# Redistributing the high/low splitting of the GELU output among ScalarE, VectorE and GpSimd with per-batch tables

A Trainium2 kernel in raw Bass, reviewed for correctness before it was run.

## The reference

~~~python
import numpy as np
import jax
import jax.numpy as jnp
def _softmax(x, axis=-1):
    return jax.nn.softmax(x, axis=axis)
def _gelu(x):
    return jax.nn.gelu(x, approximate=True)
def _silu(x):
    return jax.nn.silu(x)
def _sigmoid(x):
    return jax.nn.sigmoid(x)
def _layernorm(x, axis=-1, eps=1e-05):
    m = jnp.mean(x, axis=axis, keepdims=True)
    v = jnp.var(x, axis=axis, keepdims=True)
    return (x - m) / jnp.sqrt(v + eps)
def _scatter_add(tgt, idx, src, axis=0):
    return tgt.at[idx].add(src)
def _segment_sum(src, seg, n):
    return jax.ops.segment_sum(src, seg, n)
kernel_name = 'mk_audio_tower_d1_tok_audfeat512_r4_345cf1'
def setup_inputs(seed: int=0):
    np.random.seed(seed)
    _w = jnp.asarray
    def _rec_inputs():
        import jax
        import jax.numpy as jnp
        _rk = jax.random.key(seed)
        x = -6.41493e-05 + 1.00002 * jax.random.normal(jax.random.fold_in(_rk, 1), (8, 750, 80), jnp.float32)
        return x
    x = _rec_inputs()
    def _L0_tok_setup():
        import jax, jax.numpy as jnp
        import numpy as np
        CTX = np.array([-2, -1, 0, 1, 2])
        STRIDE = 1
        EPS = 1e-05
        key = jax.random.key(seed)
        k1, k2, k3 = jax.random.split(key, 3)
        B, L, D = (64, 500, 80)
        O, K = (128, D * len(CTX))
        x = jax.random.normal(k1, (B, L, D), dtype=jnp.float32)
        W = jax.random.normal(k2, (O, K), dtype=jnp.float32) * (1.0 / np.sqrt(K))
        b = jax.random.normal(k3, (O,), dtype=jnp.float32) * 0.01
        gamma = jnp.ones((O,), dtype=jnp.float32)
        beta = jnp.zeros((O,), dtype=jnp.float32)
        return {'x': x, 'W': W, 'b': b, 'gamma': gamma, 'beta': beta}
    _L0_tok_all = _L0_tok_setup()
    _L0_tok_in = {k: v for k, v in _L0_tok_all.items() if k in ('W', 'b', 'gamma', 'beta')}
    del _L0_tok_all
    def _L0_attn_setup():
        import jax, jax.numpy as jnp
        import numpy as np
        key = jax.random.key(seed)
        x = jax.random.normal(key, (4, 1024, 128), dtype=jnp.float32)
        return {'x': x}
    _L0_attn_all = _L0_attn_setup()
    _L0_attn_in = {k: v for k, v in _L0_attn_all.items() if k in ()}
    del _L0_attn_all
    def _L0_ffn_setup():
        import jax, jax.numpy as jnp
        import numpy as np
        def _haar_dwt2(x):
            a = x[:, ::2, ::2]
            b = x[:, ::2, 1::2]
            c = x[:, 1::2, ::2]
            d = x[:, 1::2, 1::2]
            ll = (a + b + c + d) * 0.5
            lh = (a + b - c - d) * 0.5
            hl = (a - b + c - d) * 0.5
            hh = (a - b - c + d) * 0.5
            return (ll, lh, hl, hh)
        def _haar_idwt2(ll, lh, hl, hh):
            a = (ll + lh + hl + hh) * 0.5
            b = (ll + lh - hl - hh) * 0.5
            c = (ll - lh + hl - hh) * 0.5
            d = (ll - lh - hl + hh) * 0.5
            B, H2, W2 = ll.shape
            out = jnp.zeros((B, 2 * H2, 2 * W2), ll.dtype)
            out = out.at[:, ::2, ::2].set(a)
            out = out.at[:, ::2, 1::2].set(b)
            out = out.at[:, 1::2, ::2].set(c)
            out = out.at[:, 1::2, 1::2].set(d)
            return out
        def _interp_linear_last(x, m):
            n = x.shape[-1]
            pos = jnp.linspace(0.0, 1.0, m, dtype=x.dtype) * (n - 1)
            i0 = jnp.clip(jnp.floor(pos).astype(jnp.int32), 0, n - 2)
            w = pos - i0.astype(x.dtype)
            return x[..., i0] * (1.0 - w) + x[..., i0 + 1] * w
        key = jax.random.key(seed)
        k0, k1, k2 = jax.random.split(key, 3)
        b, f, c, hidden = (128, 64, 128, 512)
        x = jax.random.normal(k0, (b, f, c), dtype=jnp.float32)
        fc1_w = jax.random.normal(k1, (hidden, c), dtype=jnp.float32) * 0.02
        fc1_b = jnp.zeros((hidden,), dtype=jnp.float32)
        fc2_w = jax.random.normal(k2, (c // 2, hidden), dtype=jnp.float32) * 0.02
        fc2_b = jnp.zeros((c // 2,), dtype=jnp.float32)
        return {'x': x, 'fc1_w': fc1_w, 'fc1_b': fc1_b, 'fc2_w': fc2_w, 'fc2_b': fc2_b}
    _L0_ffn_all = _L0_ffn_setup()
    _L0_ffn_in = {k: v for k, v in _L0_ffn_all.items() if k in ('fc1_w', 'fc1_b', 'fc2_w', 'fc2_b')}
    del _L0_ffn_all
    return {'x': x, 'L0_tok_W': _L0_tok_in['W'], 'L0_tok_b': _L0_tok_in['b'], 'L0_tok_gamma': _L0_tok_in['gamma'], 'L0_tok_beta': _L0_tok_in['beta'], 'L0_ffn_fc1_w': _L0_ffn_in['fc1_w'], 'L0_ffn_fc1_b': _L0_ffn_in['fc1_b'], 'L0_ffn_fc2_w': _L0_ffn_in['fc2_w'], 'L0_ffn_fc2_b': _L0_ffn_in['fc2_b']}
def reference(x, L0_tok_W, L0_tok_b, L0_tok_gamma, L0_tok_beta, L0_ffn_fc1_w, L0_ffn_fc1_b, L0_ffn_fc2_w, L0_ffn_fc2_b):
    import jax
    import jax.numpy as jnp
    def _L0_tok_ref(x, W, b, gamma, beta):
        import jax, jax.numpy as jnp
        import numpy as np
        CTX = np.array([-2, -1, 0, 1, 2])
        STRIDE = 1
        EPS = 1e-05
        B, L, D = x.shape
        ctx = jnp.asarray(CTX)
        vi = jnp.arange(-int(CTX.min()), L - int(CTX.max()), STRIDE)
        idx = vi[:, None] + ctx[None, :]
        g = x[:, idx, :]
        g = g.reshape(B, vi.shape[0], -1)
        y = jnp.einsum('blk,ok->blo', g, W) + b
        y = jax.nn.relu(y)
        mean = jnp.mean(y, axis=(0, 1))
        var = jnp.var(y, axis=(0, 1))
        return (y - mean) * jax.lax.rsqrt(var + EPS) * gamma + beta
    def _L0_attn_ref(x):
        import jax, jax.numpy as jnp
        import numpy as np
        raw_weights = jnp.einsum('btk,bsk->bts', x, x)
        weights = jax.nn.softmax(raw_weights, axis=2)
        y = jnp.einsum('bts,bsk->btk', weights, x)
        return y
    def _L0_ffn_ref(x, fc1_w, fc1_b, fc2_w, fc2_b):
        import jax, jax.numpy as jnp
        import numpy as np
        def _haar_dwt2(x):
            a = x[:, ::2, ::2]
            b = x[:, ::2, 1::2]
            c = x[:, 1::2, ::2]
            d = x[:, 1::2, 1::2]
            ll = (a + b + c + d) * 0.5
            lh = (a + b - c - d) * 0.5
            hl = (a - b + c - d) * 0.5
            hh = (a - b - c + d) * 0.5
            return (ll, lh, hl, hh)
        def _haar_idwt2(ll, lh, hl, hh):
            a = (ll + lh + hl + hh) * 0.5
            b = (ll + lh - hl - hh) * 0.5
            c = (ll - lh + hl - hh) * 0.5
            d = (ll - lh - hl + hh) * 0.5
            B, H2, W2 = ll.shape
            out = jnp.zeros((B, 2 * H2, 2 * W2), ll.dtype)
            out = out.at[:, ::2, ::2].set(a)
            out = out.at[:, ::2, 1::2].set(b)
            out = out.at[:, 1::2, ::2].set(c)
            out = out.at[:, 1::2, 1::2].set(d)
            return out
        def _interp_linear_last(x, m):
            n = x.shape[-1]
            pos = jnp.linspace(0.0, 1.0, m, dtype=x.dtype) * (n - 1)
            i0 = jnp.clip(jnp.floor(pos).astype(jnp.int32), 0, n - 2)
            w = pos - i0.astype(x.dtype)
            return x[..., i0] * (1.0 - w) + x[..., i0 + 1] * w
        b, f, c = x.shape
        ll, lh, hl, hh = _haar_dwt2(x)
        ll_up = _interp_linear_last(ll, c)
        h = jax.nn.gelu(jnp.einsum('bfc,hc->bfh', ll_up, fc1_w) + fc1_b, approximate=False)
        ll_new = jnp.einsum('bfh,oh->bfo', h, fc2_w) + fc2_b
        return _haar_idwt2(ll_new, lh, hl, hh)
    h = _L0_tok_ref(x, L0_tok_W, L0_tok_b, L0_tok_gamma, L0_tok_beta)
    h = h + _L0_attn_ref(_layernorm(h, axis=-1))
    h = h + _L0_ffn_ref(_layernorm(h, axis=-1), L0_ffn_fc1_w, L0_ffn_fc1_b, L0_ffn_fc2_w, L0_ffn_fc2_b)
    return h
_drawn_inputs = setup_inputs
def setup_inputs(seed=0):
    import zlib
    import numpy as np
    out = dict(_drawn_inputs(seed))
    spreads = {'L0_tok_gamma': (1.0, 0.2),
     'L0_tok_beta': (0.0, 0.1),
     'L0_ffn_fc1_b': (0.0, 0.8),
     'L0_ffn_fc2_b': (0.0, 0.425)}
    factors = {'L0_tok_b': 8.0, 'L0_ffn_fc1_w': 7.437, 'L0_ffn_fc2_w': 6.547}
    for name, (base, spread) in spreads.items():
        noise = np.random.default_rng([zlib.crc32(name.encode()), seed]).standard_normal(out[name].shape)
        drawn = base * np.exp(spread * noise) if base else spread * noise
        out[name] = jnp.asarray(drawn.astype(out[name].dtype))
    for name, factor in factors.items():
        out[name] = (out[name] * factor).astype(out[name].dtype)
    return out
~~~

## The kernel before

This version passed the check below.

Parts that the change does not touch are left out, as marked.

~~~python
import concourse.bass as bass
from concourse import mybir
from contextlib import ExitStack
FP32 = mybir.dt.float32
F32R = mybir.dt.float32r
FP16 = mybir.dt.float16
ALU = mybir.AluOpType
ACT = mybir.ActivationFunctionType
B, L, D = 8, 750, 80
TAPS = 5
C = 128
HID = 512
T = L - (TAPS - 1)
NP = T // 2
P = 128
EPS = 1e-5
NB = -(-NP // P)
NT = 2 * NB
ROWS = [min(P, NP - P * j) for j in range(NB)]
NPE = NP + 1
TPAD = NP + P * NB
ZW = 2 * NPE + P
PF = 2 * D
PB = PF - P
SPAN = 3
NPX = L // 2
XROWS = [min(P, NPX - P * j) for j in range(NB)]
XW = P + SPAN * PB
WPAD = D + P + SPAN * PF
X_DMAS = 5
KC = HID // P
CH = C // 2
RSQRT_STEPS = 10
LN_STEPS = 5 + RSQRT_STEPS
WARM_START = 9
WARM_NORM, WARM_Z = 6, 20
WHOLE = 2
SHIFT = -64.0
def tower_kernel(nc, x, tok_w, tok_b, tok_gamma, tok_beta, fc1_w, fc1_b, fc2_w, fc2_b, consts, out):
    ctx = ExitStack()
    with ctx:
        def sb(name, shape, dt=FP32):
            return ctx.enter_context(nc.sbuf_tensor(name, shape, dt))
        def ps(name, shape, dt=FP32):
            return ctx.enter_context(nc.psum_tensor(name, shape, dt))
        def sem(name):
            return ctx.enter_context(nc.semaphore(name))
        warm = sb("warm", [P, 512], FP16)
        cst = sb("cst", [P, 2 * P])
        interp2, dup = cst[:, 0:P], cst[:, P:2 * P]
        ident = sb("ident", [P, P])[:, :]
        ident16 = sb("ident16", [P, P], FP16)
        wpad = sb("wpad", [P, WPAD])
        wb = sb("wb", [P, 2, SPAN, PB])
        bias_c = sb("bias_c", [P, 1])
        gamma_c = sb("gamma_c", [P, 1])
        beta_c = sb("beta_c", [P, 1])
        fc1_rows = sb("fc1_rows", [P, KC, C])
        fc1_bias = sb("fc1_bias", [P, KC])
        fc2_rows = sb("fc2_rows", [CH, HID])
        fc2_bias = sb("fc2_bias", [P, 1])
# ... lines 62 to 66 left out
        fc1_lo = sb("fc1_lo", [P, HID], F32R)
        fc2_hl = sb("fc2_hl", [P, KC, 2, CH], F32R)
        xin = [sb(f"xin{u}", [P, NB, XW]) for u in range(2)]
        xa_hi = [sb(f"xa_hi{u}", [P, NPX + 1], F32R) for u in range(2)]
# ... lines 71 to 129 left out
        ll_ps = bank67[:, 0, 0:NPE]
        f_ps = bank03
        u_ps = bank67
        d_ps = bank45
# ... lines 134 to 172 left out
        ln_step = sem("ln_step")
        z_ok, z_hi_ok, z_lo_ok = sem("z_ok"), sem("z_hi_ok"), sem("z_lo_ok")
        z_tr = sem("z_tr")
        zt_hi_ok, zt_lo_ok = sem("zt_hi_ok"), sem("zt_lo_ok")
        s_mm = sem("s_mm")
        e_ok = sem("e_ok")
        o_mm = sem("o_mm")
        rden_ok, h2_ok, n_ok = sem("rden_ok"), sem("h2_ok"), sem("n_ok")
        q_ok, ll2_ok, ll_hi_ok, ll_lo_ok = sem("q_ok"), sem("ll2_ok"), sem("ll_hi_ok"), sem("ll_lo_ok")
        r_ok = sem("r_ok")
        ll_tr = sem("ll_tr")
        ll_t_ok = sem("ll_t_ok")
        ll_last_ok = sem("ll_last_ok")
        f_mm = sem("f_mm")
        g_ok = sem("g_ok")
        g_hi_dve, g_hi_act = sem("g_hi_dve"), sem("g_hi_act")
        g_lo_dve, g_lo_pool = sem("g_lo_dve"), sem("g_lo_pool")
        u_mm, u_ok, d_mm, o_ok = sem("u_mm"), sem("u_ok"), sem("d_mm"), sem("o_ok")
        block = ctx.enter_context(nc.Block())
        x_v = x.rearrange("b (p two) d -> b p (two d)", two=2)
        out_v = out.rearrange("b (p two) c -> b p (two c)", two=2)
        FULL = P * (NB - 1)
        def tile_cols(i):
            return (i // NB) * NP + (i % NB) * P
        def split_count(b, k):
            return (KC - 1) * b + k + 1 + (1 if b > WHOLE else 0)
        def last_count(b):
            return b + 1 if b < WHOLE else b
        @block.sync
        def _(sp):
            def load_x(b, u):
                sp.dma_start(xin[u][:, 0:NB - 1, 0:PF], x_v[b, 0:FULL, :].rearrange("(j p) n -> p j n", p=P))\
                  .then_inc(x_in[u], 16)
                sp.dma_start(xin[u][0:XROWS[-1], NB - 1, 0:PF], x_v[b, FULL:NPX, :]).then_inc(x_in[u], 16)
                for s in range(1, SPAN):
                    sp.dma_start(xin[u][:, 0:NB - 1, P + s * PB:P + (s + 1) * PB],
                                 x_v[b, s:s + FULL, P:PF].rearrange("(j p) n -> p j n", p=P)).then_inc(x_in[u], 16)
                at = x_v[b, FULL + 1:FULL + 2, P:PF].offset
                sp.dma_start(xin[u][0:ROWS[-1], NB - 1, PF:XW].rearrange("p (s n) -> p s n", n=PB),
                             bass.AP(tensor=x.tensor, offset=at, ap=[[PF, ROWS[-1]], [PF, SPAN - 1], [1, PB]]))\
                  .then_inc(x_in[u], 16)
            load_x(0, 0)
            load_x(1, 1)
            sp.dma_start(bias_c[:, :], tok_b.rearrange("(p a) -> p a", a=1)).then_inc(bias_in, 16)
            sp.wait_ge(x_tr, 1)
            load_x(2, 0)
            sp.dma_start(cst[:, :], consts[:, 0:2 * P]).then_inc(cst_in, 16)
            sp.dma_start(fc1_rows[:, :, :], fc1_w.rearrange("(k p) c -> p k c", p=P)).then_inc(fc_in, 16)
            sp.dma_start(fc2_rows[:, :], fc2_w).then_inc(fc_in, 16)
            sp.wait_ge(x_tr, 2)
            load_x(3, 1)
            for col, src in ((gamma_c, tok_gamma), (beta_c, tok_beta)):
                sp.dma_start(col[:, :], src.rearrange("(p a) -> p a", a=1)).then_inc(col_in, 16)
            for k in range(KC):
                sp.dma_start(fc1_bias[:, k:k + 1], fc1_b[P * k:P * k + P].rearrange("(p a) -> p a", a=1))\
                  .then_inc(col_in, 16)
            sp.dma_start(fc2_bias[0:CH, :], fc2_b.rearrange("(p a) -> p a", a=1)).then_inc(col_in, 16)
# ... lines 230 to 249 left out
        def _(pool):
            pool.memset(shift_c[:, :], SHIFT).then_inc(cleared, 1)
            pool.memset(minus_half[:, :], -0.5)
            pool.memset(wpad[:, 0:D], 0.0)
            pool.memset(wpad[:, D + TAPS * D:], 0.0).then_inc(cleared, 1)
            for u in range(2):
                pool.memset(xa_hi[u][:, NPX:NPX + 1].bitcast(FP32), 0.0)
                pool.memset(xa_lo[u][:, NPX:NPX + 1].bitcast(FP32), 0.0)
                pool.memset(xb_hi[u][:, NP:NPE].bitcast(FP32), 0.0)
                pool.memset(xb_lo[u][:, NP:NPE].bitcast(FP32), 0.0)
            pool.memset(y[:, B * T:], 0.0)
            pool.memset(zt_hi[:, 2 * NPE:], 0.0)
            pool.memset(zt_lo[:, 2 * NPE:], 0.0)
            pool.memset(e[:, :, T:], 1.0)
            pool.memset(u_sb[0][:, NPE:], 0.0)
            pool.memset(u_sb[1][:, NPE:], 0.0).then_inc(r_ok, 1)
            for u in range(2):
                pool.memset(z[u][:, :, C:C + 1], 1.0).then_inc(cleared, 1)
            pool.wait_ge(bn_step, 2)
            pool.tensor_tensor(bn_rstd[:, :], bn_var[:, :], minus_half[:, 0:1], ALU.pow).then_inc(bn_rstd_ok, 1)
            pool.wait_ge(folded_ok, 1)
            pool.tensor_tensor(fc2_hl[:, :, 1, :], fc2_raw.rearrange("p (k c) -> p k c", c=CH),
                               fc2_hl[:, :, 0, :].bitcast(FP32), ALU.subtract)
            pool.tensor_tensor(fc1_lo[:, :], fc1_raw, fc1_hi[:, :].bitcast(FP32), ALU.subtract)\
                .then_inc(fold_ok, 1)
            pool.wait_ge(ln0_step, 4)
            pool.tensor_tensor(ln_rstd[:, NT:], ln_var[:, NT:], minus_half[:, :], ALU.pow).then_inc(rstd0_ok, 1)
            def residual(b):
                pool.wait_ge(n_ok, b + 1)
                pool.tensor_tensor(r[:, b, :, :, :].rearrange("p j t c -> p t j c"),
                                   h2[:, :, :].rearrange("p (t j) c -> p t j c", t=2),
                                   n[:, :, :].rearrange("p (t j) c -> p t j c", t=2), ALU.add).then_inc(r_ok, 1)
            with pool.Fori(0, B - 1) as b:
                residual(b)
            def split_g(b, u):
                if not (isinstance(b, int) and b < 2):
                    pool.wait_ge(u_mm, b - 1)
                for k in range(KC if b == WHOLE else KC - 1):
                    pool.wait_ge(g_hi_act, split_count(b, k))
                    pool.tensor_tensor(g_lo[u][:, k, :], g[u][:, k, :],
                                       g_hi[u][:, k, :].bitcast(FP32), ALU.subtract).then_inc(g_lo_pool, 1)
            for b in range(B):
                split_g(b, b % 2)
                if b == 4:
                    residual(B - 1)
        @block.tensor
        def _(pe):
            def keep_warm(products):
                for _ in range(products):
                    nc.tensor.matmul(warm_ps, warm[:, 0:P], warm[:, :], start=True, stop=True)
            def transpose_w(par):
                off = D * (1 - par)
                for s in range(SPAN):
                    nc.tensor.transpose(wt_ps[:, par, s, :], wpad[:, off + PF * s:off + PF * s + P], ident)
                if par == 0:
                    pe.wait_ge(wb_ok, 1)
                nc.tensor.transpose(wt_ps[0:SPAN * PB, par, SPAN, :],
                                    wb[:, par, :, :].rearrange("p s n -> p (s n)"), ident).then_inc(wt_tr, 1)
            def transpose_x(b, u, turn):
                pe.wait_ge(x_in[u], 16 * X_DMAS * (turn + 1))
                if not (isinstance(b, int) and b == 0):
                    pe.wait_ge(x_lo_ok, b)
                for j in range(NB):
                    last = nc.tensor.transpose(xa_ps[:, P * j:P * j + XROWS[j]], xin[u][0:XROWS[j], j, 0:P],
                                               ident[0:XROWS[j], 0:XROWS[j]])
                if isinstance(b, int) and b == 0:
                    last.then_inc(xa0_tr, 1)
                for j in range(NB):
# ... lines 318 to 320 left out
            def context_products(b, u):
                for par in range(2):
                    if not (isinstance(b, int) and b == 0):
                        pe.wait_ge(y_ok, 2 * b - 1 + par)
                    k = 0
                    for w, (xa, xb), ready in ((w_hi, (xa_hi, xb_hi), x_hi_ok), (w_hi, (xa_lo, xb_lo), x_lo_ok),
                                               (w_lo, (xa_hi, xb_hi), None)):
                        first = isinstance(b, int) and b == 0 and par == 0 and k == 0
                        if par == 0 and ready is not None and not first:
                            pe.wait_ge(ready, b + 1)
                        if ready is None and isinstance(b, int) and b == 0:
                            pe.wait_ge(w_lo_ok, par + 1)
                        for s in range(SPAN + 1):
                            if s < SPAN:
                                lhs, rhs = w[:, par, s, :], xa[u][:, s:s + NPE]
                            else:
                                if first:
                                    pe.wait_ge(x_hi_ok, 1)
# ... lines 339 to 344 left out
                    last.then_inc(y_mm, 1)
                    if par == 0 and isinstance(b, int) and b == 0:
                        transpose_x(1, 1, 0)
                        pe.wait_ge(w_hi_ok, 2)
# ... lines 349 to 374 left out
            pe.wait_ge(fct_ok, 1)
            nc.tensor.matmul(fold_ps, interp2, fc1_t[:, :], start=True, stop=True).then_inc(fold_mm, 1)
            def start_attention():
                pe.wait_ge(y_ok, 2 * B)
                keep_warm(WARM_NORM)
                pe.wait_ge(x_lo_ok, B)
                for par in range(2):
# ... lines 382 to 385 left out
                    for j in range(NB):
                        at = par * NP + P * j
                        last = nc.tensor.transpose(h0_ps[:, par, j, :], h_ch[:, at:at + P], ident)
                    last.then_inc(h_even_tr if par == 0 else h_tr, 1)
                keep_warm(WARM_Z)
                pe.wait_ge(ident16_ok, 1)
                pe.wait_ge(h_ok, 1)
                pe.wait_ge(folded_ok, 1)
                for part, zs in enumerate((z_hi, z_lo)):
                    for par in range(2):
                        if part == 0:
                            pe.wait_ge(z_hi_ok if par == 0 else z_hi_odd_ok, 1)
                        else:
                            pe.wait_ge(z_lo_even_ok if par == 0 else z_lo_ok, 1)
                        for j in range(NB):
                            rows = min(P, NPE - P * j)
                            last = nc.tensor.transpose(zt0_ps[part][par][:, P * j:P * j + rows],
                                                       zs[0:rows, NB * par + j, :],
                                                       ident16[0:rows, 0:rows])
                        last.then_inc(z_even_tr if par == 0 else z_tr, 1)
            def transpose_h(b):
                pe.wait_ge(h_ch_ok, b + 1)
# ... lines 408 to 435 left out
            def scores(b, i):
                at = (i // NB) * NPE + (i % NB) * P
                if not (isinstance(b, int) and b == 0 and i < 2):
                    pe.wait_ge(e_ok, NT * b + i - 1)
                for par in range(2):
                    cols = slice(par * NPE, par * NPE + NP)
                    dst = s_ps[:, i % 2, par, 0:NP]
                    nc.tensor.matmul(dst, zt_hi[:, at:at + P], zt_hi[:, cols], start=True, stop=False)
                    nc.tensor.matmul(dst, zt_hi[:, at:at + P], zt_lo[:, cols], start=False, stop=False)
                    last = nc.tensor.matmul(dst, zt_lo[:, at:at + P], zt_hi[:, cols], start=False, stop=True)
                last.then_inc(s_mm, 1)
            def attend(b, zu, i):
                par, j = i // NB, i % NB
                if j == 0:
                    if isinstance(b, int) and b == 0:
                        pe.wait_ge(y_ok, 2 * B)
                    else:
                        pe.wait_ge(h2_ok, 2 * b - 1 + par)
                for k in range(NT):
# ... lines 455 to 458 left out
                                            e[0:rows, k, tile_cols(i):tile_cols(i) + P],
                                            z[zu][0:rows, k, :], start=(k == 0), stop=(k == NT - 1))
                if j == NB - 1:
                    last.then_inc(o_mm, 1)
            def hidden(b):
                if b == B - 1:
                    pe.wait_ge(ll_last_ok, 1)
                else:
                    pe.wait_ge(ll_t_ok, b + 2)
                for k in range(KC):
                    if isinstance(b, int) and b == 0:
                        pe.wait_ge(e_ok, B * NT)
                    else:
                        pe.wait_ge(g_ok, KC * b - (KC - 1) + k)
                    rhs = ll_t[:, b, :]
                    nc.tensor.matmul(f_ps[:, k, 0:NPE], fc1_hi[:, P * k:P * k + P], rhs, start=True, stop=False)
                    nc.tensor.matmul(f_ps[:, k, 0:NPE], fc1_lo[:, P * k:P * k + P], rhs, start=False, stop=True)\
                      .then_inc(f_mm, 1)
            def project(b, u):
                if isinstance(b, int) and b < 2:
                    pe.wait_ge(ll_t_ok, B)
                else:
                    pe.wait_ge(u_ok, b - 1)
                for k in range(KC):
                    if k == KC - 1 and b != WHOLE:
                        pe.wait_ge(g_hi_dve, last_count(b))
                    else:
                        pe.wait_ge(g_hi_act, split_count(b, k))
                    lhs = fc2_hl[:, k, :, :].rearrange("p a c -> p (a c)")
                    nc.tensor.matmul(u_ps[:, u, 0:NPE], lhs, g_hi[u][:, k, :], start=(k == 0), stop=False)
                    if k == KC - 1 and b != WHOLE:
                        pe.wait_ge(g_lo_dve, last_count(b))
                    else:
                        pe.wait_ge(g_lo_pool, split_count(b, k))
                    last = nc.tensor.matmul(u_ps[:, u, 0:NPE], lhs, g_lo[u][:, k, :], start=False, stop=(k == KC - 1))
                last.then_inc(u_mm, 1)
            def attention(b, u, first=False, last=False):
                pe.wait_ge(zt_hi_ok, b + 1)
                pe.wait_ge(zt_lo_ok, b + 1)
                scores(b, 0)
                scores(b, 1)
                if not last:
                    transpose_h(b + 1)
                for i in range(2, NT):
                    scores(b, i)
                attend(b, u, 0)
                attend(b, u, 1)
                if last:
                    pe.wait_ge(fold_ok, 1)
                    hidden(0)
                attend(b, u, 2)
                if last:
                    transpose_ll(b - 1, ll_ps)
                attend(b, u, 3)
                if last:
                    hidden(1)
                else:
                    pe.wait_ge(h_ok, b + 2)
                    transpose_z(b + 1)
                attend(b, u, 4)
                if last:
                    project(0, 0)
                    hidden(2)
                elif not first:
                    pe.wait_ge(zt_hi_ok, b + 2)
                    transpose_ll(b - 1, ll_ps)
                attend(b, u, 5)
            start_attention()
            attention(0, 0, first=True)
            with pe.Fori(0, B // 2 - 1) as i:
                attention(2 * i + 1, 1)
                attention(2 * i + 2, 0)
            attention(B - 1, 1, last=True)
            def spread(b, u):
                pe.wait_ge(u_ok, b + 1)
                if isinstance(b, int) and b == 0:
                    pe.wait_ge(h2_ok, 2 * B)
                elif b > 1:
                    pe.wait_ge(o_ok, b - 1)
                for j in range(NB):
                    last = nc.tensor.matmul(d_ps[:, u, C * j:C * j + C], u_sb[u][:, P * j:P * j + P], dup,
                                            start=True, stop=True)
                last.then_inc(d_mm, 1)
            project(1, 1)
# ... lines 543 to 565 left out
        def _(act):
# ... lines 567 to 569 left out
            nc.scalar.activation(table_c[:, :], shift_c[:, :], ACT.Exp)
            nc.scalar.activation(ln_off[:, 0:1], shift_c[:, :], ACT.Copy).then_inc(ll_t_ok, 1)
            def weights_hi(par):
                act.wait_ge(wt_tr, par + 1)
# ... lines 574 to 576 left out
            def frames_hi(b, u):
                if isinstance(b, int) and b == 0:
                    act.wait_ge(xa0_tr, 1)
                    nc.scalar.activation(xa_hi[u][:, 0:NPX], xa_ps, ACT.Copy).then_inc(xa0_hi_ok, 1)
                    act.wait_ge(x_tr, 1)
                else:
# ... lines 583 to 585 left out
                    nc.scalar.activation(xa_hi[u][:, 0:NPX], xa_ps, ACT.Copy)
                nc.scalar.activation(xb_hi[u][:, 0:NP], xb_ps, ACT.Copy).then_inc(x_hi_ok, 1)
            def relu(b):
                for par in range(2):
                    act.wait_ge(y_mm, 2 * b + par + 1)
                    nc.scalar.activation(y[:, bass.ds(b * T + par * NP, NP)], y_ps[:, par, 0:NP], ACT.Relu,
                                         bias=bias_c[:, :]).then_inc(y_ok, 1)
            weights_hi(0)
            frames_hi(0, 0)
# ... lines 595 to 603 left out
            relu(B - 1)
            nc.scalar.activation(ident16[:, :], ident, ACT.Copy).then_inc(ident16_ok, 1)
            act.wait_ge(col_in, 16 * (3 + KC))
            act.wait_ge(fct_tr, 1)
            nc.scalar.activation(fc1_t[:, :], fc1t_ps, ACT.Copy).then_inc(fct_ok, 1)
            nc.scalar.activation(fc2_hl[:, :, 0, :], fc2t_ps.rearrange("p (k c) -> p k c", c=CH), ACT.Copy)
            nc.scalar.activation(fc2_raw, fc2t_ps, ACT.Copy)
            def normalise_channels(b):
                act.wait_ge(h_tr, b)
                nc.scalar.activation(h_ch[:, :], y[:, bass.ds(b * T, TPAD)], ACT.Identity,
                                     bias=bn_shift[:, :], scale=bn_scale[:, :]).then_inc(h_ch_ok, 1)
            def copy_h(b, u):
                act.wait_ge(h_tr, b + 1)
                if not (isinstance(b, int) and b < 2):
                    act.wait_ge(h2_ok, 2 * b - 2)
                nc.scalar.activation(h[u][:, :, :], h_ps, ACT.Copy).then_inc(h_ok, 1)
            def exponentials(b, i):
                act.wait_ge(s_mm, NT * b + i + 1)
                if i == 0 and not (isinstance(b, int) and b == 0):
                    act.wait_ge(o_mm, 2 * b)
                nc.scalar.activation(e[:, i, 0:T].rearrange("p (a n) -> p a n", a=2), s_ps[:, i % 2, :, 0:NP],
                                     ACT.Exp, bias=shift_c[:, :]).then_inc(e_ok, 1)
            def copy_zt_hi(b):
                act.wait_ge(z_tr, 2 * b + 1)
                if not (isinstance(b, int) and b == 0):
                    act.wait_ge(s_mm, NT * b)
                nc.scalar.activation(zt_hi[:, 0:2 * NPE], zt_ps[:, 0, 0:2 * NPE], ACT.Copy).then_inc(zt_hi_ok, 1)
            def second_norm(b):
                act.wait_ge(off_ok, b + 1)
                act.wait_ge(r_ok, b + 1)
                for i in range(NT):
                    last = nc.scalar.activation(n[:, i, :], h2[:, i, :], ACT.Identity,
                                                bias=ln_off[:, i:i + 1], scale=ln_rstd[:, i:i + 1])
                last.then_inc(n_ok, 1)
            def copy_ll(b, src):
                act.wait_ge(ll_tr, b + 2)
                nc.scalar.activation(ll_t[:, b, :], src, ACT.Copy).then_inc(ll_t_ok, 1)
            def attention(b, u, first=False, last=False):
                exponentials(b, 0)
                exponentials(b, 1)
                if not last:
                    copy_h(b + 1, 1 - u)
                for i in range(2, NT):
                    exponentials(b, i)
                if not last and not (isinstance(b, int) and b == B - 2):
                    normalise_channels(b + 2)
                if not first:
                    second_norm(b - 1)
                if not last:
                    copy_zt_hi(b + 1)
                if last:
                    gelu(0, 0)
                if not first:
                    copy_ll(b - 1, ll_ps)
                if last:
                    gelu(1, 1)
            def gelu(b, u):
                for k in range(KC):
                    act.wait_ge(f_mm, KC * b + k + 1)
                    if k == 0 and b >= 2:
                        act.wait_ge(g_lo_dve, last_count(b - 2))
                        act.wait_ge(g_lo_pool, split_count(b - 1, -1))
                    nc.scalar.activation(g[u][:, k, :], f_ps[:, k, 0:NPE], ACT.Gelu,
                                         bias=fc1_bias[:, k:k + 1]).then_inc(g_ok, 1)
                    if k == 1 and not (isinstance(b, int) and b < 2):
                        act.wait_ge(u_mm, b - 1)
                    if k > 0:
                        act.wait_ge(g_ok, KC * b + k)
                        nc.scalar.activation(g_hi[u][:, k - 1, :], g[u][:, k - 1, :], ACT.Copy)\
                          .then_inc(g_hi_act, 1)
                if b == WHOLE:
                    act.wait_ge(g_ok, KC * b + KC)
                    nc.scalar.activation(g_hi[u][:, KC - 1, :], g[u][:, KC - 1, :], ACT.Copy)\
                      .then_inc(g_hi_act, 1)
            def start_attention():
                act.wait_ge(bn_ok, 2)
                nc.scalar.activation(h_ch[:, 0:NB * P], y[:, 0:NB * P], ACT.Identity,
                                     bias=bn_shift[:, :], scale=bn_scale[:, :]).then_inc(h_ch_ok, 1)
                act.wait_ge(fold_mm, 1)
                nc.scalar.activation(fc1_hi[:, :], fold_ps, ACT.Copy)
                nc.scalar.activation(fc1_raw, fold_ps, ACT.Copy).then_inc(folded_ok, 1)
                for par in range(2):
                    if par == 0:
                        act.wait_ge(st_even_ok, 1)
                    else:
                        act.wait_ge(st2_ok, 1)
                    last = nc.scalar.activation(h[0][:, NB * par:NB * par + NB, :], h0_ps[:, par, :, :], ACT.Copy)
                last.then_inc(h_ok, 1)
                normalise_channels(1)
                act.wait_ge(h_ok, 1)
                act.wait_ge(off0_ok, 1)
                for i in range(NB, NT):
                    last = nc.scalar.activation(z[0][:, i, 0:C], h[0][:, i, :], ACT.Identity,
                                                bias=ln_off[:, i:i + 1], scale=ln_rstd[:, NT + i:NT + i + 1])
                last.then_inc(z_odd_ok, 1)
                act.wait_ge(z_odd_ok, 1)
                nc.scalar.activation(z_hi[:, NB:NT, :], z[0][:, NB:NT, 0:C], ACT.Copy).then_inc(z_hi_odd_ok, 1)
                act.wait_ge(z_even_tr, 1)
                nc.scalar.activation(zt_hi[:, 0:NPE], zt0_ps[0][0], ACT.Copy)
                act.wait_ge(z_tr, 1)
                nc.scalar.activation(zt_hi[:, NPE:2 * NPE], zt0_ps[0][1], ACT.Copy).then_inc(zt_hi_ok, 1)
            start_attention()
            attention(0, 0, first=True)
            with act.Fori(0, B // 2 - 2) as i:
                attention(2 * i + 1, 1)
                attention(2 * i + 2, 0)
            attention(B - 3, 1)
            attention(B - 2, 0)
            attention(B - 1, 1, last=True)
            gelu(2, 0)
            gelu(3, 1)
# ... lines 715 to 720 left out
        def _(dve):
# ... lines 722 to 730 left out
            def frames_lo(b, u):
                if isinstance(b, int) and b == 0:
                    dve.wait_ge(xa0_hi_ok, 1)
                else:
                    dve.wait_ge(x_hi_ok, b + 1)
                nc.vector.tensor_tensor(xa_lo[u][:, 0:NPX], xa_ps, xa_hi[u][:, 0:NPX].bitcast(FP32), ALU.subtract)
                if isinstance(b, int) and b == 0:
                    dve.wait_ge(x_hi_ok, 1)
                nc.vector.tensor_tensor(xb_lo[u][:, 0:NP], xb_ps, xb_hi[u][:, 0:NP].bitcast(FP32), ALU.subtract)\
                  .then_inc(x_lo_ok, 1)
            def channel_stats(b):
# ... lines 742 to 764 left out
            dve.wait_ge(y_st, 2 * B)
            dve.wait_ge(col_in, 16 * (3 + KC))
            nc.vector.bn_aggr(bn_mv[:, :], bn[:, :, :].rearrange("p a s -> p (a s)")).then_inc(bn_step, 1)
            dve.wait_ge(bn_step, 1)
# ... lines 769 to 863 left out
            def copy_zt_lo(b):
                if not (isinstance(b, int) and b == 0):
                    dve.wait_ge(s_mm, NT * b)
                dve.wait_ge(z_tr, 2 * b + 2)
                nc.vector.tensor_copy(zt_lo[:, 0:2 * NPE], zt_ps[:, 1, 0:2 * NPE]).then_inc(zt_lo_ok, 1)
            def attention(b, u, first=False, last=False):
                if not first:
                    add_attention(b - 1, 1 - u)
                if not last:
                    first_stats(b + 1, 1 - u)
                layer_norms(NT if first else 0, NT if last else 2 * NT, b, 2 * b + 2 if not last else 2 * B - 1)
                if not first:
                    second_offsets()
                if not last:
                    first_norm(b + 1, 1 - u)
                if not first:
                    band(b - 1)
                if not last:
                    copy_zt_lo(b + 1)
            def start_attention():
                nc.vector.tensor_scalar(h_ch[:, NB * P:], y[:, NB * P:TPAD], bn_scale[:, :], bn_shift[:, :],
                                        ALU.mult, ALU.add).then_inc(h_ch_odd_ok, 1)
                for par in range(2):
                    dve.wait_ge(h_even_tr if par == 0 else h_tr, 1)
                    for j in range(NB):
                        last = nc.vector.bn_stats(ln[:, NT + NB * par + j, :], h0_ps[:, par, j, :])
                    last.then_inc(st_even_ok if par == 0 else st2_ok, 1)
                dve.wait_ge(st2_ok, 1)
                nc.vector.tensor_tensor(ln_dif[:, NT:], ln[:, NT:, 1], ln[:, NT:, 4], ALU.subtract)
                nc.vector.tensor_tensor(ln_sum[:, NT:, :], ln[:, NT:, 1:3], ln[:, NT:, 4:6], ALU.add)\
                  .then_inc(ln0_step, 1)
# ... lines 895 to 907 left out
                for i in range(NB):
                    last = nc.vector.tensor_scalar(z[0][:, i, 0:C], h[0][:, i, :], ln_mean[:, NT + i:NT + i + 1],
                                                   ln_rstd[:, NT + i:NT + i + 1], ALU.subtract, ALU.mult)
                last.then_inc(z_ok, 1)
                dve.wait_ge(z_ok, 1)
                nc.vector.tensor_copy(z_hi[:, 0:NB, :], z[0][:, 0:NB, 0:C]).then_inc(z_hi_ok, 1)
                dve.wait_ge(z_hi_ok, 1)
                nc.vector.tensor_tensor(z_lo[:, 0:NB, :], z[0][:, 0:NB, 0:C], z_hi[:, 0:NB, :], ALU.subtract)\
                  .then_inc(z_lo_even_ok, 1)
                dve.wait_ge(z_hi_odd_ok, 1)
                nc.vector.tensor_tensor(z_lo[:, NB:NT, :], z[0][:, NB:NT, 0:C], z_hi[:, NB:NT, :], ALU.subtract)\
                  .then_inc(z_lo_ok, 1)
                dve.wait_ge(z_even_tr, 2)
                nc.vector.tensor_copy(zt_lo[:, 0:NPE], zt0_ps[1][0])
                dve.wait_ge(z_tr, 2)
                nc.vector.tensor_copy(zt_lo[:, NPE:2 * NPE], zt0_ps[1][1]).then_inc(zt_lo_ok, 1)
            dve.wait_ge(bn_ok, 2)
            start_attention()
            attention(0, 0, first=True)
            with dve.Fori(0, B // 2 - 1) as i:
                attention(2 * i + 1, 1)
                attention(2 * i + 2, 0)
            attention(B - 1, 1, last=True)
            def split_g(b, u):
                if not (isinstance(b, int) and b < 2):
                    dve.wait_ge(u_mm, b - 1)
                dve.wait_ge(g_ok, KC * b + KC)
                k = KC - 1
                nc.vector.tensor_copy(g_hi[u][:, k, :], g[u][:, k, :]).then_inc(g_hi_dve, 1)
                dve.wait_ge(g_hi_dve, last_count(b))
                nc.vector.tensor_tensor(g_lo[u][:, k, :], g[u][:, k, :], g_hi[u][:, k, :].bitcast(FP32),
                                        ALU.subtract).then_inc(g_lo_dve, 1)
            def band_change(b, u):
                dve.wait_ge(u_mm, b + 1)
                if b >= 2:
                    dve.wait_ge(d_mm, b - 1)
                if b == B - 1:
                    dve.wait_ge(ll_last_ok, 1)
                else:
                    dve.wait_ge(ll_t_ok, b + 2)
                nc.vector.scalar_tensor_tensor(u_sb[u][:, 0:NPE], u_ps[:, u, 0:NPE], fc2_bias[:, :],
                                               ll_t[:, b, :].bitcast(FP32), ALU.add, ALU.subtract)\
                  .then_inc(u_ok, 1)
            def finish(b, u):
                dve.wait_ge(d_mm, b + 1)
                dve.wait_ge(r_ok, b + 2)
                dv = d_ps[:, u, 0:NB * C].rearrange("p (j c) -> p j c", c=C)
                for blocks in ((slice(0, NB),) if b < B - 1 else (slice(0, NB - 1), slice(NB - 1, NB))):
                    rv = r[:, b, blocks, :, :]
                    change = dv[:, blocks, :].unsqueeze(2).broadcast_to(rv.shape)
                    nc.vector.tensor_tensor(rv, change, rv, ALU.add).then_inc(o_ok, 1)
            split_g(0, 0)
            split_g(1, 1)
            band_change(0, 0)
            add_attention(B - 1, 1)
            band_change(1, 1)
# ... lines 964 to 987 left out
_INS = ['x', 'L0_tok_W', 'L0_tok_b', 'L0_tok_gamma', 'L0_tok_beta', 'L0_ffn_fc1_w', 'L0_ffn_fc1_b',
        'L0_ffn_fc2_w', 'L0_ffn_fc2_b']
def _shape_constants():
# ... lines 991 to 998 left out
    half[np.arange(C) // 2, np.arange(C)] = 0.5
    return np.concatenate([a, a, np.concatenate([half, half], 0), np.eye(P, dtype=np.float32)], 1)
def kernel(**inputs):
    import numpy as _np
# ... lines 1003 to 1010 left out
    for name, a in arrays.items():
        args.append(nc.dram_tensor(name, a.shape, _mybir.dt.from_np(a.dtype), kind="ExternalInput").ap())
    args.append(nc.dram_tensor("out", (B, T, C), _mybir.dt.float32, kind="ExternalOutput").ap())
# ... lines 1014 to 1017 left out
~~~

## The change

The GELU output of each batch is split into a float32r high part and a remainder, four chunks per batch, before the second feed-forward product. The change replaces the single special batch `WHOLE` with two tables, `HIGH_ON_DVE` and `LOW_ON_DVE`, which say per batch which chunks VectorE rounds and which it subtracts. For batches 0, 1, 6 and 7, VectorE now also rounds chunk 2, which takes a copy off ScalarE while GpSimd still subtracts that chunk. All semaphore targets on `g_hi_dve`, `g_hi_act`, `g_lo_dve` and `g_lo_pool` come from one counting helper, `parts`, so that every engine reads the same tables.

~~~diff
--- before.py
+++ after.py
@@ -33,9 +33,10 @@
 RSQRT_STEPS = 10
 LN_STEPS = 5 + RSQRT_STEPS
 WARM_START = 9
 WARM_NORM, WARM_Z = 6, 20
-WHOLE = 2
+HIGH_ON_DVE = ((2, 3), (2, 3), (), (3,), (3,), (3,), (2, 3), (2, 3))
+LOW_ON_DVE = ((3,), (3,), (), (3,), (3,), (3,), (3,), (3,))
 SHIFT = -64.0
 def tower_kernel(nc, x, tok_w, tok_b, tok_gamma, tok_beta, fc1_w, fc1_b, fc2_w, fc2_b, consts, out):
     ctx = ExitStack()
     with ctx:
@@ -193,12 +194,10 @@
         out_v = out.rearrange("b (p two) c -> b p (two c)", two=2)
         FULL = P * (NB - 1)
         def tile_cols(i):
             return (i // NB) * NP + (i % NB) * P
-        def split_count(b, k):
-            return (KC - 1) * b + k + 1 + (1 if b > WHOLE else 0)
-        def last_count(b):
-            return b + 1 if b < WHOLE else b
+        def parts(table, b, k, listed):
+            return sum((c in table[a]) == listed for a in range(b + 1) for c in range(KC if a < b else k + 1))
         @block.sync
         def _(sp):
             def load_x(b, u):
                 sp.dma_start(xin[u][:, 0:NB - 1, 0:PF], x_v[b, 0:FULL, :].rearrange("(j p) n -> p j n", p=P))\
@@ -283,10 +282,15 @@
                 residual(b)
             def split_g(b, u):
                 if not (isinstance(b, int) and b < 2):
                     pool.wait_ge(u_mm, b - 1)
-                for k in range(KC if b == WHOLE else KC - 1):
-                    pool.wait_ge(g_hi_act, split_count(b, k))
+                for k in range(KC):
+                    if k in LOW_ON_DVE[b]:
+                        continue
+                    if k in HIGH_ON_DVE[b]:
+                        pool.wait_ge(g_hi_dve, parts(HIGH_ON_DVE, b, k, True))
+                    else:
+                        pool.wait_ge(g_hi_act, parts(HIGH_ON_DVE, b, k, False))
                     pool.tensor_tensor(g_lo[u][:, k, :], g[u][:, k, :],
                                        g_hi[u][:, k, :].bitcast(FP32), ALU.subtract).then_inc(g_lo_pool, 1)
             for b in range(B):
                 split_g(b, b % 2)
@@ -479,18 +483,18 @@
                     pe.wait_ge(ll_t_ok, B)
                 else:
                     pe.wait_ge(u_ok, b - 1)
                 for k in range(KC):
-                    if k == KC - 1 and b != WHOLE:
-                        pe.wait_ge(g_hi_dve, last_count(b))
+                    if k in HIGH_ON_DVE[b]:
+                        pe.wait_ge(g_hi_dve, parts(HIGH_ON_DVE, b, k, True))
                     else:
-                        pe.wait_ge(g_hi_act, split_count(b, k))
+                        pe.wait_ge(g_hi_act, parts(HIGH_ON_DVE, b, k, False))
                     lhs = fc2_hl[:, k, :, :].rearrange("p a c -> p (a c)")
                     nc.tensor.matmul(u_ps[:, u, 0:NPE], lhs, g_hi[u][:, k, :], start=(k == 0), stop=False)
-                    if k == KC - 1 and b != WHOLE:
-                        pe.wait_ge(g_lo_dve, last_count(b))
+                    if k in LOW_ON_DVE[b]:
+                        pe.wait_ge(g_lo_dve, parts(LOW_ON_DVE, b, k, True))
                     else:
-                        pe.wait_ge(g_lo_pool, split_count(b, k))
+                        pe.wait_ge(g_lo_pool, parts(LOW_ON_DVE, b, k, False))
                     last = nc.tensor.matmul(u_ps[:, u, 0:NPE], lhs, g_lo[u][:, k, :], start=False, stop=(k == KC - 1))
                 last.then_inc(u_mm, 1)
             def attention(b, u, first=False, last=False):
                 pe.wait_ge(zt_hi_ok, b + 1)
@@ -657,25 +661,22 @@
                     copy_ll(b - 1, ll_ps)
                 if last:
                     gelu(1, 1)
             def gelu(b, u):
-                for k in range(KC):
-                    act.wait_ge(f_mm, KC * b + k + 1)
-                    if k == 0 and b >= 2:
-                        act.wait_ge(g_lo_dve, last_count(b - 2))
-                        act.wait_ge(g_lo_pool, split_count(b - 1, -1))
-                    nc.scalar.activation(g[u][:, k, :], f_ps[:, k, 0:NPE], ACT.Gelu,
-                                         bias=fc1_bias[:, k:k + 1]).then_inc(g_ok, 1)
-                    if k == 1 and not (isinstance(b, int) and b < 2):
+                for k in range(KC + 1):
+                    if k < KC:
+                        act.wait_ge(f_mm, KC * b + k + 1)
+                        if k == 0 and b >= 2:
+                            act.wait_ge(g_lo_dve, parts(LOW_ON_DVE, b - 2, KC - 1, True))
+                            act.wait_ge(g_lo_pool, parts(LOW_ON_DVE, b - 2, KC - 1, False))
+                        nc.scalar.activation(g[u][:, k, :], f_ps[:, k, 0:NPE], ACT.Gelu,
+                                             bias=fc1_bias[:, k:k + 1]).then_inc(g_ok, 1)
+                    if k == 1 and b >= 2:
                         act.wait_ge(u_mm, b - 1)
-                    if k > 0:
+                    if k > 0 and k - 1 not in HIGH_ON_DVE[b]:
                         act.wait_ge(g_ok, KC * b + k)
                         nc.scalar.activation(g_hi[u][:, k - 1, :], g[u][:, k - 1, :], ACT.Copy)\
                           .then_inc(g_hi_act, 1)
-                if b == WHOLE:
-                    act.wait_ge(g_ok, KC * b + KC)
-                    nc.scalar.activation(g_hi[u][:, KC - 1, :], g[u][:, KC - 1, :], ACT.Copy)\
-                      .then_inc(g_hi_act, 1)
             def start_attention():
                 act.wait_ge(bn_ok, 2)
                 nc.scalar.activation(h_ch[:, 0:NB * P], y[:, 0:NB * P], ACT.Identity,
                                      bias=bn_shift[:, :], scale=bn_scale[:, :]).then_inc(h_ch_ok, 1)
@@ -928,16 +929,17 @@
                 attention(2 * i + 1, 1)
                 attention(2 * i + 2, 0)
             attention(B - 1, 1, last=True)
             def split_g(b, u):
-                if not (isinstance(b, int) and b < 2):
+                if b >= 2:
                     dve.wait_ge(u_mm, b - 1)
-                dve.wait_ge(g_ok, KC * b + KC)
-                k = KC - 1
-                nc.vector.tensor_copy(g_hi[u][:, k, :], g[u][:, k, :]).then_inc(g_hi_dve, 1)
-                dve.wait_ge(g_hi_dve, last_count(b))
-                nc.vector.tensor_tensor(g_lo[u][:, k, :], g[u][:, k, :], g_hi[u][:, k, :].bitcast(FP32),
-                                        ALU.subtract).then_inc(g_lo_dve, 1)
+                for k in HIGH_ON_DVE[b]:
+                    dve.wait_ge(g_ok, KC * b + k + 1)
+                    nc.vector.tensor_copy(g_hi[u][:, k, :], g[u][:, k, :]).then_inc(g_hi_dve, 1)
+                    if k in LOW_ON_DVE[b]:
+                        dve.wait_ge(g_hi_dve, parts(HIGH_ON_DVE, b, k, True))
+                        nc.vector.tensor_tensor(g_lo[u][:, k, :], g[u][:, k, :], g_hi[u][:, k, :].bitcast(FP32),
+                                                ALU.subtract).then_inc(g_lo_dve, 1)
             def band_change(b, u):
                 dve.wait_ge(u_mm, b + 1)
                 if b >= 2:
                     dve.wait_ge(d_mm, b - 1)
~~~

## The check

The check is the build for the chip, then a run in the instruction-level simulator with its race detector on. The run must end, and the outputs must be finite and agree with the reference within bounds. The ways it can end:

A. it passes
B. a data race: two accesses to the same memory (SBUF, PSUM or DRAM) that nothing orders, a PSUM bank conflict among them
C. a semaphore race: a wait that different increments can meet, or an increment or clear that is not ordered with a wait and can change what the wait sees
D. deadlock or hang: instructions wait on each other for ever, whether the build finds the cycle, the simulator stops, or the run times out
E. NaN or inf turns up in an output or on the way
F. wrong values: finite, but they differ from the reference by more than the check allows
G. a read of memory that was never written or still holds another tile's data, or an access out of bounds
H. the build refuses the kernel: no space, an operand or instruction that the hardware rules do not allow, or a check of the builder such as low-precision accumulation
I. the chip stops the program with an error

## The review, before the run

The tables keep batches 2 to 5 as they were: batch 2 has nothing on VectorE, and batches 3 to 5 have chunk 3 only. The real change is chunk 2 of batches 0, 1, 6 and 7. VectorE now writes its high part, and GpSimd still writes its low part.

**Counts.** `parts(table, b, k, listed)` counts entries up to and including chunk k of batch b. Running totals after batches 0 to 7:
- `g_hi_dve`: 2, 4, 4, 5, 6, 7, 9, 11. VectorE increments once per entry of `HIGH_ON_DVE[b]`, in ascending k.
- `g_hi_act`: 2, 4, 8, 11, 14, 17, 19, 21. ScalarE copies chunk k-1 when `k - 1 not in HIGH_ON_DVE[b]`; the extra trip k = 4 covers chunk 3 of batch 2.
- `g_lo_pool`: 3, 6, 10, 13, 16, 19, 22, 25, unchanged from before.
- `g_lo_dve`: 1, 2, 2, 3, 4, 5, 6, 7, unchanged.

Sample waits agree. Project 0 chunk 2 needs `g_hi_dve` 1 and `g_lo_pool` 3. Project 6 chunk 2 needs `g_hi_dve` 8, which is exactly VectorE's eighth copy. Every LOW entry is also a HIGH entry, so nesting the subtraction inside `for k in HIGH_ON_DVE[b]` drops nothing. Each of these semaphores has one incrementing engine, so no wait can be met by a foreign increment.

**Read after write, chunk 2.** ScalarE writes `g` and raises `g_ok`. VectorE waits `g_ok, KC * b + k + 1`, which is 3 for batch 0 and is that chunk's own count. GpSimd waits `g_hi_dve` before reading both `g` and `g_hi`, and so inherits ScalarE's write through VectorE. PE waits on `g_hi_dve`, then on `g_lo_pool`. For chunk 3, VectorE waits on its own `g_hi_dve` before subtracting. The Trainium skill's VectorE page says a same-engine read-after-write needs this.

**Reuse of `g`.** `gelu(b)` for b >= 2 waits for all low parts of batch b-2 on both semaphores. VectorE's new read of chunk 2 finishes before GpSimd's subtraction can start, so `g_lo_pool` covers it. Gelu 4 waits for 2 and 10, the totals after batch 2.

**Reuse of `g_hi` and `g_lo`.** All three writers wait `u_mm, b - 1`. In ScalarE the wait sits at k == 1, ahead of the first high copy. Project b-2 itself waited for every low part, so GpSimd's read of the old `g_hi` is covered as well. The change of writer for chunk 2 (VectorE in batch 0, ScalarE in batch 2) and for chunk 3 (VectorE, ScalarE, VectorE) is ordered by the same wait.

**Deadlock.** The new edge is GpSimd waiting on VectorE's `split_g`. Project b already needed VectorE's chunk 3 of the same batch, and gelu b+2 already needed `g_lo_dve`. GpSimd finishes `residual(0..6)` before any split, and `residual(B - 1)` follows batch 4. VectorE reaches `split_g(0, 0)` and `split_g(1, 1)` without waiting on projections, as before. The edge closes no cycle.

**Shapes, dtypes, numerics.** The copies and subtractions use the same slices and the same float32r/bitcast forms as before. VectorE already rounded chunk 3, so rounding chunk 2 there adds no new kind of error. Every `g_hi` and `g_lo` chunk is still written once per batch. No PSUM bank changes owner.

**Python.** `HIGH_ON_DVE[b]` needs an integer b. The visible calls pass integers, and the old `1 if b > WHOLE` already relied on that.

The least trusted place is the unseen VectorE tail. It must call `split_g` for batches 3 to 7 without naming the removed `WHOLE`, `split_count` or `last_count`. The old version could not have called it for batch 2, because VectorE would then have added a surplus increment. If it is called for batch 2 now, it only waits `u_mm` 1.

Chances: A 0.89, B 0.02, C 0.01, D 0.03, E 0.005, F 0.01, G 0.005, H 0.025, I 0.005.

Forecast: A

## The result

The version passed the check.

## Why

The pass rests first on one property: every printed wait count on `g_hi_dve`, `g_hi_act`, `g_lo_dve` and `g_lo_pool`, and every choice of engine for a chunk, comes from the same two tables. The engine that writes a chunk is therefore the one whose semaphore its readers wait on.

**Chunk 2 of batches 0, 1, 6 and 7.** This is the only work that moves. ScalarE writes `g` and raises `g_ok`. VectorE waits `dve.wait_ge(g_ok, KC * b + k + 1)`, which is 3 for batch 0, the count of that chunk's own GELU. GpSimd waits `pool.wait_ge(g_hi_dve, parts(HIGH_ON_DVE, b, k, True))`. That orders it after VectorE's copy and, through it, after ScalarE's write of `g`. PE waits for the same high count and then for `g_lo_pool`.

**Two VectorE copies in one batch.** `g_hi_dve` now rises by two in these batches, with totals 2, 4, 4, 5, 6, 7, 9, 11. For batch 0 chunk 3 the target is 2. Had the old `last_count(0)`, which is 1, stayed there, chunk 2's copy would have met it. PE could then have read chunk 3's high part before it was written, and VectorE's subtraction would have lost its own wait.

**ScalarE's count.** The `g_hi_act` totals are 2, 4, 8, 11, 14, 17, 19, 21. Had the readers of chunk 2 in batch 0 stayed on `g_hi_act`, the old target of 3 would have been met by a copy of batch 1. The new table's unlisted count of 2 would have been met by chunk 1 of the same batch. Neither orders the read of chunk 2.

**The extra trip.** `for k in range(KC + 1)` with `k - 1 not in HIGH_ON_DVE[b]` makes ScalarE copy chunk 3 of batch 2 on the trip k = 4. With `range(KC)` that copy would be missing. `g_hi_act` would then run one short: a copy of the next batch could meet the target 8 meant for chunk 3 of batch 2, so that a chunk not rounded for that batch could be read, and the last target, 21, would not be reached, so GpSimd would wait for ever.

**Reuse of `g`.** `gelu(b)` for b of 2 or more waits for the low totals after batch b-2; for batch 4 these are 2 on `g_lo_dve` and 10 on `g_lo_pool`. VectorE's new read of chunk 2 needs no wait of its own, because GpSimd's subtraction, counted in `g_lo_pool`, starts only after that copy.

**Reuse of `g_hi` and `g_lo`.** ScalarE, VectorE and GpSimd each wait `u_mm, b - 1` before writing a buffer again. The projection that raises `u_mm` has itself waited for every low part. So the change of writer, for example chunk 2 from VectorE in batch 0 to ScalarE in batch 2, is ordered as well.

**Nested subtraction.** VectorE subtracts only inside `for k in HIGH_ON_DVE[b]`. Every chunk in `LOW_ON_DVE` is also in `HIGH_ON_DVE`. A chunk listed only in the low table would be skipped by both VectorE and GpSimd, and `g_lo_dve` would fall one short of PE's counts: the subtraction of another chunk could meet a wait too early, and the last target would not be reached.

**Not settled.** The later calls on PE, ScalarE and VectorE lie in lines left out. That they match the counts follows from the pass, not from reading. Whether the move saves time is not shown, nor is the margin to the check's bound. The slips above were not run.

## On a chip

The pass does not show how long VectorE's copies and GpSimd's subtractions hold each other up. The Trainium skill's page on SBUF says the two share an exclusively locked port pair when VectorE runs a copy in a two-port mode. Whether the rounding to float32r and the GELU table give the same bits on a chip as in the simulator is not shown by anything above.

## The review in hindsight

The forecast was right. The deciding step was the list of running totals for all four semaphores over the eight batches, with sample waits checked against it. It covered `g_hi_dve` in batches with two VectorE copies, where a count of one per batch would have broken. The second strong step was following chunk 2 through ScalarE, VectorE, GpSimd and PE, and noting that `g_lo_pool` also covers VectorE's new read of `g`.

The deadlock argument is thinner than the rest. "The edge closes no cycle" is argued for every batch from what the projection and the GELU already needed, but the order of work is followed only for VectorE's batches 0 and 1 and for GpSimd's residuals. Batches 6 and 7 carry the same new edge from VectorE to GpSimd, but their order on VectorE is in the lines left out. The review named that tail as the least trusted place and kept some chance for D and H, which fits what could be read.

## What to carry to other kernels

When work on a chunk moves between engines, recompute the running total of every semaphore per trip and compare it with each wait, above all where one engine now increments twice in a trip. Then check that the moved read is covered before its source buffer is written again, directly or through a later reader that waits for it. When tables drive several engines, check that each item is taken by exactly one engine in each role; here that needs every low entry to be a high entry too. A same-engine read-after-write on VectorE needs a wait or an explicit drain between the two instructions; the Trainium skill's VectorE page states that the DRAIN after each op does not make it safe.
